# A change to a kernel

A Trainium2 kernel in raw Bass. Each change is traced through the code before it is run; then its result is given, and at the end why.

## The inputs

The reference program's inputs, by name, type and shape:

~~~text
x: float32 [4, 512, 512]
ctx_512: float32 [4, 512, 128]
L0_xattn_q_norm_w: float32 [512]
L0_xattn_k_norm_w: float32 [128]
L0_xattn_w_out: float32 [512, 512]
L0_ffn_W_router: float32 [512, 8]
L0_ffn_W_gate: float32 [512, 1376]
L0_ffn_W_up: float32 [512, 1376]
L0_ffn_W_down: float32 [1376, 512]
L0_ffn_sA_gate: float32 [512, 8]
L0_ffn_sB_gate: float32 [8, 1376]
L0_ffn_sA_up: float32 [512, 8]
L0_ffn_sB_up: float32 [8, 1376]
L0_ffn_sA_down: float32 [1376, 8]
L0_ffn_sB_down: float32 [8, 512]
L0_ffn_A_gate: float32 [8, 512, 8]
L0_ffn_B_gate: float32 [8, 8, 1376]
L0_ffn_A_up: float32 [8, 512, 8]
L0_ffn_B_up: float32 [8, 8, 1376]
L0_ffn_A_down: float32 [8, 1376, 8]
L0_ffn_B_down: float32 [8, 8, 512]
L0_ffn_expert_bias: float32 [8]
L1_xattn_W_k: float32 [128, 128]
L1_xattn_b_k: float32 [128]
L1_xattn_ln_gamma: float32 [512]
L1_xattn_ln_beta: float32 [512]
L1_ffn_router_w: float32 [64, 512]
L1_ffn_w_gate: float32 [64, 512, 192]
L1_ffn_w_up: float32 [64, 512, 192]
L1_ffn_w_down: float32 [64, 192, 512]
~~~

## The kernel

This version passes the check below. Parts that the changes do not touch are left out, as marked.

~~~python
import concourse.bass as bass
from concourse import mybir
F32 = mybir.dt.float32
F32R = mybir.dt.float32r
BF16 = mybir.dt.bfloat16
U32 = mybir.dt.uint32
ALU = mybir.AluOpType
ACT = mybir.ActivationFunctionType
AX = mybir.AxisListType.X
P = 128
B, T, C = 4, 512, 512
NT = T // P
KC = C // P
H, G = 16, 4
HPG = H // G
HD = C // H
CKV = G * HD
ROT = HD // 2
E0, R0 = 8, 8
LR = R0 * (E0 + 1)
# ... lines 21 to 25 left out
PJ = E0 + 2 * LRS
# ... lines 27 to 36 left out
NTOK = B * T
SB, GE = 8, 8
# ... lines 39 to 47 left out
HROW = C + E1
ABSENT = -3.0e38
EPS_LN, EPS_RMS, EPS_SIM = 1e-5, 1e-5, 1e-6
class Chain:
    def __init__(self, engine, sem, per, base=0):
        self.engine, self.sem, self.per, self.base, self.n = engine, sem, per, base, 0
# ... lines 54 to 57 left out
    def post(self, instruction):
        self.n += 1
        instruction.then_inc(self.sem, 1)
        return self.n
    def need(self, n):
        self.engine.wait_ge(self.sem, self.base + n)
    def end(self):
        assert self.n == self.per, (self.sem, self.n, self.per)
def build(nc, x, ctx_in, w, out, hx, acc):
    place = {"at": 16896}
    def sb(name, shape, dt=F32):
# ... lines 69 to 72 left out
        t = nc.alloc_sbuf_tensor_at(name, shape, dt, offset=place["at"])
# ... lines 74 to 76 left out
    def sem(name):
        return nc.alloc_semaphore(name)
    PS = nc.alloc_psum_tensor("PS", [P, 8 * 512], F32)
# ... lines 80 to 88 left out
    before = sb("before", [P, P], BF16)
# ... lines 90 to 95 left out
    AT = sb("AT", [P, NT, E1])
# ... lines 97 to 100 left out
    wq_bc = sb("wq_bc", [P, C])
    wkn_bc = sb("wkn_bc", [P, CKV])
    cq = sb("cq", [P, NT, HD])
    sq = sb("sq", [P, NT, HD])
    ck = sb("ck", [P, NT, HD])
    sk = sb("sk", [P, NT, HD])
    acL = sb("acL", [P, KC, PJ], F32R)
# ... lines 108 to 113 left out
    woH = sb("woH", [P, KC, C], F32R)
    woL = sb("woL", [P, KC, C], F32R)
    acat_base = place["at"]
    acH = sb("acH", [P, KC, PJ], F32R)
    bdH = sb("bdH", [LR, C], F32R)
    bdL = sb("bdL", [LR, C], F32R)
# ... lines 120 to 126 left out
    X = sb("X", [P, NT, C])
    xin_base = place["at"]
    XIN = sb("XIN", [P, NT, C])
    CTX = sb("CTX", [P, NT, CKV])
# ... lines 131 to 136 left out
    XN = sb("XN", [P, NT, C])
    qr_base = place["at"]
    QR = sb("QR", [P, NT, C])
    KR = sb("KR", [P, NT, CKV])
    FST6 = sb("FST6", [P, 2 * NT, 6])
    FMV = sb("FMV", [P, 2 * NT, 2])
# ... lines 143 to 149 stand in the diff
    KS = sb("KS", [P, NT, P])
# ... lines 151 to 157 stand in the diff
    UN = sb("UN", [P, T])
    OT = sb("OT", [P, 2, T])
    PSTEP, PHEAD = T - P, 3 * (T - P) + T
    PT = sb("PT", [P, HPG * PHEAD + T // 2])
    P3 = sb("P3", [P, HPG * T])
    P2 = sb("P2", [P, HPG * 3 * P])
    xtf_base = place["at"]
    XTF = sb("XTF", [P, KC, T])
    Y = XN
    attention_end = place["at"]
    def prob(t, n):
        base, tile = {3: (0, P3), 2: (0, P2), 1: (0, P3), 0: (2 * T, P3)}[t]
        width = (t + 1) * P
# ... lines 171 to 198 left out
    tail_base = place["at"]
    HN = sb("HN", [P, NT, HROW])
    SCR = sb("SCR", [P, 2 * NT * E1])
    SC, SR = (SCR[:, i * NT * E1:(i + 1) * NT * E1].rearrange("p (t e) -> p t e", t=NT) for i in range(2))
# ... lines 203 to 211 left out
    assert place["at"] <= low_base + 2048
    place["at"] = lg_base
    LOW01 = sb("LOW01", [P, E1, SB], BF16)
    place["at"] = lg_base
    OVER = sb("OVER", [P, C])
# ... lines 217 to 227 stand in the diff
        place["at"] = base
        WE += [sb(f"WE{len(WE) + i}", [P, ECOLS]) for i in range(n)]
    xg_base = place["at"]
    XG = [sb(f"XG{s}", [P, HROW]) for s in range(NX)]
# ... lines 232 to 244 left out
    for base, n in ((acat_base, NY - 2), (kvt_base, 2)):
        place["at"] = base
        YE += [sb(f"YE{len(YE) + i}", [P, C]) for i in range(n)]
    def cols(g, width, at=0, n=None):
        n = width if n is None else n
        return slice(g * width + at, g * width + at + n) if isinstance(g, int) else bass.ds(g * width + at, n)
# ... lines 251 to 269 left out
    S = {n: sem(n) for n in names}
    w_loaded = [sem("w_loaded0"), sem("w_loaded1")]
    M = {n: sem("m_" + n) for n in ("idx xgt_ps xgt_sb gu_ps sil wc hm_twice hm hmt_ps hmt_sb y_ps y_sb added".split())}
    scattered = [sem("scattered_even"), sem("scattered_odd")]
    acc_zeroed, combined = sem("acc_zeroed"), sem("combined")
    lists_loaded, spread_loaded, idx_ready = sem("lists_loaded"), sem("spread_loaded"), sem("idx_ready")
    expert_loaded = [sem(f"expert_loaded{s}") for s in range(NW)]
# ... lines 277 to 288 stand in the diff
    MAX_UNITS = [(3, 0, 2, 0, 512), (3, 2, 2, 1024, 512), (2, 0, 2, 0, 512), (2, 2, 2, 1024, 512),
                 (1, 0, 4, 0, 256), (0, 0, 4, 1024, 128)]
    UNIT_PROBS = [4 - 2, 4, 6, 8, 12, 16]
    FIRST_STACKS = (0, 1, 3, 2, 4)
    MU, GP = len(MAX_UNITS), NT * HPG
# ... lines 294 to 329 left out
    class Ring:
# ... lines 331 to 338 left out
        def turn(self, engine, *unit):
            engine.wait_ge(S["ring_ps"], 1 + self.base["ring_ps"] + self.at[unit] + 1)
        def wait_out(self, engine, at):
            by = self.order[at][-1]
            name = {"a": "ring_a", "d": "ring_d", "o": "o_ready"}[by]
            engine.wait_ge(S[name], 1 + self.base[name] + self.count(at, by))
# ... lines 345 to 349 left out
        def all_out(self, engine, units):
            for by, name in (("a", "ring_a"), ("d", "ring_d"), ("o", "o_ready")):
                counts = [self.count(self.at[unit], by) for unit in units if self.order[self.at[unit]][-1] == by]
                if counts:
                    engine.wait_ge(S[name], 1 + self.base[name] + max(counts))
# ... lines 355 to 371 left out
    with nc.Block() as block:
        @block.sync
        def _(sp):
# ... lines 375 to 387 left out
            for dst, src, n in ((gam, w["gamma"], T), (bet, w["beta"], T), (ebias, w["ebias"], E0)):
                sp.dma_start(dst[:, :], bcast(src, n)).then_inc(setup_loaded, 16)
            sp.wait_ge(setup_dve, 1)
# ... lines 391 to 396 left out
            for dst, src in LISTS:
                sp.dma_start(dst[(slice(None),) * len(src.shape)], src).then_inc(lists_loaded, 16)
            def load_expert(e, s):
                sp.dma_start(WE[s][:, :], w["we"][span(e, P), :]).then_inc(expert_loaded[s], 16)
            def feed(b):
# ... lines 402 to 434 left out
                sp.dma_start(rows(out[span(b, T), :], NT), X[:, :, :]).then_inc(S["out_stored"], 16)
# ... lines 436 to 448 left out
            sp.dma_start(rows(gate_cols, NT), HN[:, :, C:HROW]).then_inc(S["hx_stored"], 16)
# ... lines 450 to 457 left out
        def _(pool):
# ... lines 459 to 463 left out
            def front_power(fb, n):
                pool.wait_ge(S["f_in"], 1 + 2 * fb + n)
                if n == 1:
                    ins = pool.tensor_tensor(finv[:, :], fvar[:, :], mhalf[:, :], ALU.pow)
                else:
# ... lines 469 to 481 stand in the diff
                gstep(pool.tensor_copy(ks[:, :, :, 0, :].bitcast(F32R), kin))
# ... lines 483 to 489 stand in the diff
                alone(pool, "pool")
                pool.tensor_tensor(qs[:, :, 1, :, :], qin, qs[:, :, 0, :, :], ALU.subtract).then_inc(S["stack_ready"], 1)
            def stacks(gi, g, n0=0, n1=HPG):
                if n0 == 0:
                    stack_keys(gi, g)
                for n in range(n0, n1):
                    stack_query(gi, g, n)
                if n1 == HPG:
                    gstep.end()
            def first_group(fb):
                pool.wait_ge(S["q_ready"], 1 + NT * (fb + 1))
                pool.wait_ge(S["k_ready"], 1 + fb + 1)
# ... lines 502 to 510 stand in the diff
            def normed(b, n, dst, ready, t0=0, t1=NT):
                pool.wait_ge(S["norm_out"], 1 + NORMS * b + n)
                alone(pool, "pool")
                for t in range(t0, t1):
                    pool.tensor_scalar(dst[:, t, 0:C], X[:, t, :], MV[:, t, 0:1], sm[1][:, t:t + 1],
                                       ALU.subtract, ALU.mult).then_inc(S[ready], 1)
# ... lines 517 to 519 left out
            def split_output(a, g):
# ... lines 521 to 525 left out
                pool.tensor_tensor(OTL[:, row(g), :], OT[:, row(g % 2), :], OTH[:, row(g), :],
                                   ALU.subtract).then_inc(S["oT_lo"], 1)
            def ffn(b):
# ... lines 529 to 536 left out
                def hidden_tail(f, slot):
                    pool.wait_ge(S["hh_ready"], 1 + b * NF + f + 1)
                    pool.tensor_tensor(HL[slot][:, :], HID[:, :], HH[slot][:, :], ALU.subtract).then_inc(S["hl_ready"], 1)
# ... lines 540 to 543 left out
                def two_chunks(i):
                    for d in (1, 2):
# ... lines 546 to 550 left out
                        if f in FRONT_Q and not last:
                            front_q(b + 1, FRONT_Q.index(f))
                for i in range(NF // 2 - 1):
                    two_chunks(i)
                for f in (NF - 2, NF - 1):
                    hidden(f, f % 2)
# ... lines 557 to 567 stand in the diff
                a, turns = b + 1, ring(b + 1)
                ffn(b)
                pool.wait_ge(S["wg_lo"], 1 + (b + 1) * NF)
                pool.wait_ge(S["wd_lo"], 1 + (b + 1) * NF)
                first_group(a)
# ... lines 573 to 629 left out
            pool.dma_start(out[0:NTOK, :].rearrange("(a f) c -> a (f c)", f=NT),
                           acc[0:NTOK, :].rearrange("(a f) c -> a (f c)", f=NT),
                           accum_op=ALU.add, max_dma_last_dim=8192).then_inc(combined, 16)
# ... lines 633 to 642 stand in the diff
                    act.activation(([KST] + QST)[item][:, :], bank(bk), ACT.Copy).then_inc(S["stack_sb_a"], 1)
            def exps(a, g, i):
                gi = a * G + g
                t, n0, nh, at, width = MAX_UNITS[i]
                act.wait_ge(S["s_max"], 1 + MU * gi + i + 1)
                for n in range(n0, n0 + nh):
                    c0, c = at + (n - n0) * width, t * HPG + n
                    act.activation(prob(t, n), PS[:, c0:c0 + (t + 1) * P], ACT.Exp, bias=NM[:, c:c + 1],
                                   accum_out=SSUM[:, c:c + 1]).then_inc(S["p_ready"], 1)
            def attention(a, turns, b):
                tail = b is not None
                def turned(g, t, n0, nh=1):
                    turns.turn(act, "P", g, t, n0, nh)
                    src = bank(turns.bank("P", g, t, n0, nh), 0, nh * (t + 1) * P)
                    src = src.rearrange("p (n j q) -> p n j q", n=nh, q=P) if nh > 1 else src.rearrange(
                        "p (j q) -> p j q", q=P)
                    act.activation(prob_T(t, n0, nh), src, ACT.Copy).then_inc(S["ring_a"], 1)
                def stack(g, item, dst):
                    turns.turn(act, "stack", g, item)
                    act.activation(dst[:, :], bank(turns.bank("stack", g, item)), ACT.Copy).then_inc(S["ring_a"], 1)
                def normed_T(name, t):
                    turns.turn(act, name, t)
                    act.activation(XTF[:, :, t * P:(t + 1) * P], bank(turns.bank(name, t)).rearrange(
                        "p (k q) -> p k q", k=KC), ACT.Copy).then_inc(S["ring_a"], 1)
                def similarity(t):
                    turns.turn(act, "sim", t)
                    act.activation(Y[:, t, :], bank(turns.bank("sim", t)), ACT.Copy).then_inc(S["ring_a"], 1)
# ... lines 670 to 673 left out
                def unload(g):
                    act.wait_ge(S["pv_ps"], 1 + a * G + g + 1)
                    act.wait_ge(S["o_ready"], 1 + a * G + g)
                    act.activation(UN[:, :], bank(6), ACT.Copy).then_inc(S["out_sb"], 1)
                exps(a, 0, 0)
                exps(a, 0, 1)
                for g in range(G):
# ... lines 681 to 719 left out
                    turned(g, 1, 2, 2)
                    if tail and g == 2:
                        exp_y(3)
                    if tail and g == 3:
                        normed_T("xT4", 2)
# ... lines 725 to 730 stand in the diff
                        turns.turn(act, "o1")
                        act.activation(OT1[:, :], bank(turns.bank("o1")), ACT.Copy,
                                       scale=float(C) ** -0.5).then_inc(S["ring_a"], 1)
                unload(G - 1)
                act.wait_ge(S["o_ready"], 1 + G * (a + 1))
                act.activation(OTH[:, G - 1, :], OT[:, (G - 1) % 2, :], ACT.Copy).then_inc(S["oT_last_hi"], 1)
# ... lines 737 to 739 left out
            def keys_values(a):
                act.wait_ge(S["ctxT_ps"], 1 + a + 1)
                act.activation(UN[:, :], bank(0), ACT.Copy).then_inc(S["ctxT_sb"], 1)
                act.wait_ge(S["kvT_ps"], 1 + a + 1)
                act.activation(KVT[:, :], bank(0), ACT.Identity, bias=bk_col[:, 0:1]).then_inc(S["kv_act"], 1)
                act.wait_ge(S["kv_ps"], 1 + a + 1)
                act.activation(KV[:, :, :], bank(0).rearrange("p (t d) -> p t d", t=NT),
                               ACT.Copy).then_inc(S["kv_row"], 1)
            def ffn(b):
                N0, N1 = NF // 2 + 1, NF // 2
                def wg_hi(f, slot, loads):
                    act.wait_ge(w_loaded[slot], 16 * loads)
                    act.activation(WHI[slot][:, 0:WD], WRAW[slot][:, 0:WD], ACT.Copy).then_inc(S["wg_hi"], 1)
                act.wait_ge(S["op_ps"], 1 + NT * b + 1)
                wg_hi(0, 0, b * N0 + 1)
                def normed(t):
                    act.activation(XN[:, t, :], X[:, t, :], ACT.Identity, bias=sm[4][:, t:t + 1],
                                   scale=sm[1][:, t:t + 1]).then_inc(S["xn_ready"], 1)
                def turned(t):
                    act.wait_ge(S["xT_ps"], 1 + NT * b + t + 1)
                    act.activation(XTH[:, :, t * P:(t + 1) * P], bank(TURNED_BANK[t]).rearrange(
                        "p (k q) -> p k q", k=KC), ACT.Copy).then_inc(S["xT_hi"], 1)
# ... lines 762 to 770 left out
                act.activation(r8[0][:, :, :], projected[:, :, 0:E0], ACT.Exp, scale=-1.0).then_inc(S["sig_ready"], 1)
                def wd_hi(slot):
                    act.activation(WHI[slot][:, WD:WSPLIT], WRAW[slot][:, WD:WSPLIT], ACT.Copy).then_inc(S["wd_hi"], 1)
# ... lines 774 to 789 left out
                for h in range(2):
                    act.wait_ge(S["lx_ps"], 1 + 2 * b + h + 1)
                    act.activation(LX1[0:RE, h, :], bank(6 + h, parts=RE), ACT.Copy).then_inc(S["lx_hi"], 1)
                    act.activation(LX2[:, h, :], bank(6 + h, parts=LRS), ACT.Copy).then_inc(S["lx_hi"], 1)
                act.wait_ge(S["wxT_ps"], 1 + b + 1)
                act.activation(WXT[:, :], bank(3, parts=LR), ACT.Copy).then_inc(S["wxT_sb"], 1)
# ... lines 796 to 802 left out
                act.activation(LDH[:, :], LD[:, :], ACT.Copy).then_inc(S["ld_hi"], 1)
            def last_tail(b):
                for t in range(NT):
                    act.wait_ge(S["xT3_ps"], 1 + t + 1)
                    act.activation(XTF[:, :, t * P:(t + 1) * P], bank(t).rearrange("p (k q) -> p k q", k=KC),
                                   ACT.Copy).then_inc(S["xT3_sb"], 1)
                act.wait_ge(S["o1_ps"], 1 + 1)
                act.activation(OT1[:, :], bank(4), ACT.Copy, scale=float(C) ** -0.5).then_inc(S["o1_sb"], 1)
                for t in range(NT):
                    act.wait_ge(S["y_ready"], 1 + NT * b + t + 1)
                    act.activation(Y[:, t, :], Y[:, t, :], ACT.Exp, bias=nmx[:, t:t + 1],
                                   accum_out=ssum[:, t:t + 1]).then_inc(S["e_ready"], 1)
                for t in range(NT):
# ... lines 816 to 821 stand in the diff
            for b in range(B - 1):
                ffn(b)
                first_group(b + 1)
# ... lines 825 to 829 left out
            for t in range(NT):
                act.wait_ge(S["low_01"], 1 + t + 1)
                act.activation(LOW4[1][t][:, :, :], LOW4[0][t][:, :, :], ACT.Copy,
                               scale=numbers[:, 1:2]).then_inc(S["low_ready"], 1)
                act.activation(LOW4[2][t][:, :, :], LOW4[0][t][:, :, :], ACT.Copy,
                               scale=float(NTOK - T + t * P)).then_inc(S["low_ready"], 1)
            def gathered_T(e, u):
                act.wait_ge(M["xgt_ps"], 1 + e + 1)
                act.wait_ge(M["gu_ps"], 1 + e - 1 if not isinstance(e, int) or e > 1 else 1)
                act.activation(XGT[u][:, :, :], bank(u).rearrange("p (k q) -> p k q", k=KC),
                               ACT.Copy).then_inc(M["xgt_sb"], 1)
# ... lines 841 to 844 left out
            def expert_out(e, s):
# ... lines 846 to 848 left out
                act.activation(YE[s % NY][:, :].rearrange("p (h c) -> p h c", h=2),
                               PS[:, 5 * 512:7 * 512].rearrange("p (h c) -> p h c", h=2)[:, :, 0:CH], ACT.Copy).then_inc(M["y_sb"], 1)
# ... lines 851 to 863 left out
        def _(dve):
            step = Chain(dve, S["dve_step"], None)
            gstep = Chain(dve, S["g_dve"], DVE_G)
            fstep = Chain(dve, S["f_dve"], KSTEPS["f_dve"])
            def sig(instruction, name, value):
# ... lines 869 to 875 stand in the diff
                for i in range(2 * NT):
                    ins = dve.bn_stats(FST6[:, i, :], CTX[:, i, :] if i < NT else XIN[:, i - NT, :])
                    if i < 2 * NT - 1:
                        ins.then_inc(S["f_dve"], 1)
                        fstep.n += 1
                    else:
                        fstep(ins)
                for i in range(2 * NT):
                    alone(dve, "dve")
                    ins = dve.bn_aggr(FMV[:, i, :], FST6[:, i, :])
                    if i < 2 * NT - 1:
                        ins.then_inc(S["f_dve"], 1)
                        fstep.n += 1
                    else:
                        fstep(ins)
                fstep(dve.tensor_tensor(fscale[:, :], FMV[:, 0:NT, 0], FMV[:, 0:NT, 0], ALU.mult))
                fstep(dve.tensor_tensor(fscale[:, :], fscale[:, :], FMV[:, 0:NT, 1], ALU.add))
# ... lines 893 to 903 stand in the diff
                return ap.rearrange("p (h d) -> p h d", d=HD)[:, :, a:z]
            def front_q(fb, t, qab=(QA, QB)):
                sc, mn = fscale[:, t:t + 1], FMV[:, NT + t, 0:1]
                def turned(dst, a0, a1, table, b0, b1):
                    return dve.scalar_tensor_tensor(out=heads(dst, b0, b1), in0=heads(XW, a0, a1), scalar=sc,
                                                    in1=table[:, t, b0:b1].unsqueeze(1).broadcast_to([P, H, b1 - b0]),
                                                    op0=ALU.mult, op1=ALU.mult)
                fstep(dve.scalar_tensor_tensor(out=XW, in0=XIN[:, t, :], scalar=mn, in1=wq_bc[:, :], op0=ALU.subtract,
# ... lines 912 to 918 stand in the diff
                def turned(dst, a0, a1, table, b0, b1):
                    return dve.tensor_tensor(groups(dst, b0, b1), groups(XW, a0, a1),
                                             table[:, :, b0:b1].unsqueeze(2).broadcast_to([P, NT, G, b1 - b0]), ALU.mult)
                fstep(dve.tensor_tensor(per_row, CTX[:, :, :], finv[:, 0:NT].unsqueeze(2).broadcast_to([P, NT, CKV]),
                                        ALU.mult))
                fstep(dve.tensor_tensor(per_row, per_row, wkn_bc[:, :].unsqueeze(1).broadcast_to([P, NT, CKV]), ALU.mult))
                fstep(turned(QA, 0, HD, ck, 0, HD))
                fstep(turned(QB, ROT, HD, sk, 0, ROT))
                fstep(turned(QB, 0, ROT, sk, ROT, HD))
                sig(dve.tensor_tensor(KR[:, :, :].rearrange("p t c -> p (t c)"), QA, QB, ALU.add), "k_ready", fb + 1)
            setup = Chain(dve, setup_dve, None)
# ... lines 930 to 951 stand in the diff
                sig(dve.tensor_scalar(sm[0][:, t0:t1], MV[:, t0:t1, 1], eps, None, ALU.add), "norm_in", NORMS * b + n)
            def aggregate(t0=0, t1=NT):
                alone(dve, "dve")
                for t in range(t0, t1):
                    n = step.post(dve.bn_aggr(MV[:, t, :], ST6[:, t, :]))
                step.need(n)
            def stats(tile, make, name, first):
                for t in range(NT + 1):
                    if t < NT:
                        make(t)
                    if t > 0:
                        dve.wait_ge(S[name], 1 + first + t)
# ... lines 964 to 966 left out
            def normed(b, n, dst, ready, t0=0, t1=NT):
                inverse_root(b, n)
                for t in range(t0, t1):
                    dve.tensor_scalar(dst[:, t, 0:C], X[:, t, :], MV[:, t, 0:1], sm[1][:, t:t + 1],
                                      ALU.subtract, ALU.mult).then_inc(S[ready], 1)
# ... lines 972 to 986 left out
            def x3(t):
                dve.scalar_tensor_tensor(out=X[:, t, :], in0=Y[:, t, :], scalar=sm[2][:, t:t + 1],
                                         in1=X[:, t, :], op0=ALU.mult, op1=ALU.add).then_inc(S["x3_ready"], 1)
            def stats_x3(b, t):
                dve.wait_ge(S["x3_ready"], 1 + NT * b + t + 1)
# ... lines 992 to 997 stand in the diff
                    dve.wait_ge(S["s_ps"], 1 + MU * gi + i + 1)
                    src = PS[:, at:at + nh * width].rearrange("p (n k) -> p n k", n=nh)[:, :, 0:(t + 1) * P]
                    dve.tensor_reduce(NM[:, t * HPG + n0:t * HPG + n0 + nh], src, AX, ALU.max,
                                      negate=True).then_inc(S["s_max"], 1)
                def turned(g, t, n0, nh=1):
                    turns.turn(dve, "P", g, t, n0, nh)
                    src = bank(turns.bank("P", g, t, n0, nh), 0, nh * (t + 1) * P)
                    src = src.rearrange("p (n j q) -> p n j q", n=nh, q=P) if t == 1 else src.rearrange(
                        "p (j q) -> p j q", q=P)
                    dve.tensor_copy(prob_T(t, n0, nh), src).then_inc(S["ring_d"], 1)
                def stack(g, item, dst):
                    turns.turn(dve, "stack", g, item)
                    dve.tensor_copy(dst[:, :], bank(turns.bank("stack", g, item))).then_inc(S["ring_d"], 1)
                def divisors(g):
# ... lines 1012 to 1015 left out
                    dve.tensor_copy(RDB[:, :, :], RD[:, :].unsqueeze(2).broadcast_to(
                        [P, NT * HPG, HD])).then_inc(S["sums_inv"], 1)
                def normalise(g):
# ... lines 1019 to 1024 left out
                    dve.tensor_tensor(OT[:, g % 2, :], bank(turns.bank("inverse", g)), UN[:, :],
                                      ALU.mult).then_inc(S["o_ready"], 1)
                def stats_y(t):
                    turns.out(dve, "sim", t)
                    return step.post(dve.bn_stats(ST6[:, t, :], Y[:, t, :]))
                gstep.base, gstep.n = a * G * DVE_G, 0
                scaled, shifted, n = [0] * NT, [0] * NT, 0
                maximum(0, 0)
# ... lines 1033 to 1040 stand in the diff
                        x3(3)
                        n = stats_x3(b, 0)
                    maximum(g, 3)
                    if y:
                        scaled[1] = scale_y(1, Y[:, 1, :])
# ... lines 1046 to 1064 left out
                    if y:
                        peak_y(0, shifted[0])
                        shifted[1] = shift_y(1, scaled[1])
                    maximum(g, 5)
                    if y:
                        peak_y(1, shifted[1])
# ... lines 1071 to 1076 stand in the diff
                        peak_y(2, shifted[2])
                        shifted[3] = shift_y(3, scaled[3])
                    if x:
# ... lines 1080 to 1084 left out
                    if tail and g == 1:
                        n = stats_y(1)
                    if y:
# ... lines 1088 to 1093 stand in the diff
                    divisors(g)
                    if y:
                        divide_y(b, 0, 2)
                        x3(0)
                    turned(g, 0, 0, 4)
# ... lines 1099 to 1145 left out
            def positions(b, bk):
                dve.wait_ge(S["pos_ps"], 1 + b + 1)
                whole, rest = AT[:, :, :].bitcast(U32), SC[:, :, :].bitcast(U32)
# ... lines 1149 to 1156 left out
            def high(t, dst):
# ... lines 1158 to 1183 left out
            def last_list():
# ... lines 1185 to 1190 left out
                parts = bank(7).rearrange("p (g e c) -> p g e c", g=E1 // GE, c=SB)
# ... lines 1192 to 1223 left out
            def ffn(b):
                last = b == B - 1
                def turned_rest(t):
                    dve.wait_ge(S["xT_hi"], 1 + NT * b + t + 1)
                    sl = slice(t * P, (t + 1) * P)
# ... lines 1229 to 1300 left out
                fdone = KSTEPS["f_dve"] - 3 * NT - 5
                def two_chunks(i):
                    for d in (1, 2):
# ... lines 1304 to 1308 left out
                        if f == 3 and not last:
                            front_scales(b + 1)
                        if b > 0:
# ... lines 1312 to 1318 stand in the diff
                    two_chunks(i)
                chunk(NF - 2, 1)
# ... lines 1321 to 1327 stand in the diff
                chunk(NF - 1, 0, last=True)
                if b > 0:
                    list_step(b - 1, NF - 1)
# ... lines 1331 to 1335 left out
                def x2(t):
                    dve.wait_ge(S["ffn_ps"], 1 + NT * b + t + 1)
                    dve.tensor_tensor(X[:, t, :], bank(4 + t), X[:, t, :], ALU.add).then_inc(S["x2_ready"], 1)
                stats(row_x, x2, "x2_ready", NT * b)
                variances(b, 3, EPS_LN)
            def last_tail(b):
# ... lines 1342 to 1344 left out
                scaled, shifted = [scale_y(t, bank(t)) for t in range(NT)], [0] * NT
# ... lines 1346 to 1362 left out
                normed(b, 5, HN, "xn4_ready")
                dve.wait_ge(S["lgt_ps"], 1 + b + 1)
                gates_begin(b, bank(4, 0, NT * E1).rearrange("p (t e) -> p t e", t=NT))
# ... lines 1366 to 1371 stand in the diff
                attention(b + 1, ring(b + 1), b)
                after_attention(b + 1)
            ffn(B - 1)
            last_tail(B - 1)
            def gated(e, s, r):
# ... lines 1377 to 1381 left out
                dve.scalar_tensor_tensor(out=HM[u][:, F1:2 * P], in0=SL[u][:, P:F1], scalar=WC[u][:, 0:1],
                                         in1=bank(2 + u, F1 + P, 2 * F1), op0=ALU.mult,
                                         op1=ALU.mult).then_inc(M["hm_twice"], 1)
                dve.scalar_tensor_tensor(out=HM[u][:, 0:F1], in0=SL[u][:, :], scalar=WC[u][:, 0:1],
                                         in1=bank(2 + u, F1, 2 * F1), op0=ALU.mult,
                                         op1=ALU.mult).then_inc(M["hm"], 1)
# ... lines 1388 to 1401 left out
        def _(pe):
# ... lines 1403 to 1413 left out
            def scores(gi, i):
                t, n0, nh, at, width = MAX_UNITS[i]
# ... lines 1416 to 1420 left out
                masks(at, nh, width, t * P).then_inc(S["s_ps"], 1)
            def first_group(fb):
                for item, bk in enumerate(FIRST_STACKS):
                    pe.wait_ge(S["stack_ready"], 1 + 5 * G * fb + item + 1)
                    if bk == 4 and fb > 0:
                        pe.wait_ge(S["x2_ready"], 1 + NT * (fb - 1) + 1)
                    for t in range(NT):
                        mm = pe.transpose(bank(bk, t * P, (t + 1) * P), ([KS] + QS)[item][:, t, :], ident[:, :])
                    mm.then_inc(S["stack_T"], 1)
                pe.wait_ge(S["stack_sb_a"], 1 + 5 * fb + 3)
                scores(fb * G, 0)
                pe.wait_ge(S["stack_sb_a"], 1 + 5 * fb + 5)
                scores(fb * G, 1)
                if fb > 0:
                    pe.wait_ge(S["x2_ready"], 1 + NT * fb)
            def attention(a, turns, b):
# ... lines 1437 to 1443 left out
                def turn(g, t, n0, nh=1):
                    first = {3: 0, 2: 4, 1: 8, 0: 12}[t]
                    pe.wait_ge(S["p_ready"], 1 + GP * (a * G + g) + first + n0 + nh)
# ... lines 1447 to 1561 left out
                def projected_out(t, k0, k1):
                    sl = slice(t * P, (t + 1) * P)
                    for k in range(k0, k1):
                        mm = three(bank(2 + t), (OTH[:, k, sl], OTL[:, k, sl]), (woH[:, k, :], woL[:, k, :]),
# ... lines 1566 to 1571 stand in the diff
                    projected_out(t, 0, KC - 1)
                pe.wait_ge(S["ctxT_sb"], 1 + a + 1)
                pe.matmul(bank(0), wk[:, :], UN[:, :], start=True, stop=True).then_inc(S["kvT_ps"], 1)
# ... lines 1575 to 1633 left out
            def ffn(b):
                def turned(t):
                    pe.wait_ge(S["xn_ready"], 1 + NT * b + t + 1)
                    for k in range(KC):
                        mm = pe.transpose(bank(TURNED_BANK[t], k * P, (k + 1) * P), XN[:, t, k * P:(k + 1) * P],
                                          ident[:, :])
                    mm.then_inc(S["xT_ps"], 1)
                def projection(t):
                    pe.wait_ge(S["xT_lo"], 1 + NT * b + t + 1)
                    sl = slice(t * P, (t + 1) * P)
# ... lines 1644 to 1658 left out
                def weights(f, slot, h, k0=0, k1=KC):
                    hi, lo = WHI[slot], WLO[slot]
                    for k in range(k0, k1):
                        c0 = k * 2 * P + h * P
                        three(half_bank(f, h), (hi[:, c0:c0 + P], lo[:, c0:c0 + P]), (XTH[:, k, :], XTL[:, k, :]),
                              k == 0, False)
                def lora(f, slot, h):
                    c0 = WB1 + h * P
# ... lines 1667 to 1705 left out
                def down(f, slot):
# ... lines 1707 to 1711 left out
                    for t in range(NT):
                        sl = slice(t * P, (t + 1) * P)
# ... lines 1714 to 1754 left out
                for t in range(NT):
                    sl = slice(t * P, (t + 1) * P)
# ... lines 1757 to 1760 left out
                for t in range(NT):
                    sl = slice(t * P, (t + 1) * P)
# ... lines 1763 to 1793 left out
            pe.wait_ge(setup_loaded, SETUP_LOADED)
# ... lines 1795 to 1843 left out
                    gathered_T(e + 1, (s + 1) % NW, r + (s + 1) // NW)
                expert_out(e - 1, (s - 1) % NW, r if s else r - 1)
            experts(pe, expert, 1, E1)
# ... lines 1847 to 1853 stand in the diff
    c = {}
    c["ident"] = np.eye(P, dtype=np.float32)
    bf = mybir.dt.np(BF16)
# ... lines 1857 to 1872 left out
    scale = float(HD) ** -0.5
# ... lines 1874 to 1932 left out
~~~

## The check

Each version is built for the chip and then run in the instruction-level simulator with its race detector on. The run must end, and the outputs must be finite and agree with the reference within bounds. A version can fail by a data race, a semaphore race, a deadlock, NaN or inf, wrong values, a read of memory that it has not written, or a refusal by the build. The simulator fills memory that was never written with NaN and refuses most reads of bytes that still belong to an earlier tile.

## Change 1, to the kernel above

~~~diff
--- before.py
+++ after.py
@@ -143,7 +143,6 @@
     fvar, finv = sb("fvar", [P, 2 * NT]), sb("finv", [P, 2 * NT])
     fvar2, fscale, fms = sb("fvar2", [P, NT]), sb("fscale", [P, NT]), sb("fms", [P, NT])
     XW, QA, QB = XN[:, 0, :], XN[:, 1, :], XN[:, 2, :]
-    FIRST_QAB = ((QA, QB), (X[:, 0, :], X[:, 1, :]))
     region = place["at"]
     OTH = sb("OTH", [P, KC, T], F32R)
     OTL = sb("OTL", [P, KC, T], F32R)
@@ -151,7 +150,6 @@
     QS = [sb(f"QS{n}", [P, NT, P]) for n in range(HPG)]
     KST = sb("KST", [P, T], F32R)
     QST = [sb(f"QST{n}", [P, T], F32R) for n in range(HPG)]
-    setup_base = place["at"]
     NM = sb("NM", [P, NT * HPG])
     SSUM = sb("SSUM", [P, NT * HPG])
     RD = sb("RD", [P, NT * HPG])
@@ -217,11 +215,13 @@
     place["at"] = lists_base
     SPREAD = sb("SPREAD", [P, SB, P])
     assert place["at"] <= tables_base
-    place["at"] = setup_base
+    place["at"] = xtf_base
     wo_raw = sb("wo_raw", [P, KC, C])
+    assert place["at"] <= attention_end
+    place["at"] = tail_base + HROW * 4
     ac_raw = sb("ac_raw", [P, KC, PJ])
     bd_raw = sb("bd_raw", [LR, C])
-    assert place["at"] <= attention_end
+    assert place["at"] <= tail_base + NT * HROW * 4
     ZR = HN[:, 0, :]
     WE = []
     for base, n in ((tables_base, 4), (xin_base, 1), (qr_base, 1), (region, NW - 6)):
@@ -277,12 +277,17 @@
     gathered = [sem(f"gathered{s}") for s in range(NX)]
     LISTS = [(before, w["before"]), (ones, w["ones"]), (steps_of, w["steps_of"]), (numbers, w["numbers"]),
              (same, w["same"])]
-    tables_loaded, setup_loaded, setup_dve, setup_act = (sem(n) for n in (
-        "tables_loaded", "setup_loaded", "setup_dve", "setup_act"))
+    tables_loaded, setup_loaded, setup_dve, setup_act, setup_pool = (sem(n) for n in (
+        "tables_loaded", "setup_loaded", "setup_dve", "setup_act", "setup_pool"))
     CONSTANTS = [(ident, w["ident"]), (identb, w["identb"]), (mask_qk, w["mask_qk"]),
                  (wk, w["wk"]), (low_rows, w["low_rows"]),
                  (rw, w["rw"]), (wo_raw, w["wo"]), (ac_raw, w["acat"]), (bd_raw, w["bdown"])]
     SETUP_LOADED = 16 * (len(CONSTANTS) + 4)
+    def front_base(fb):
+        return KSTEPS["f_dve"] * fb + KSTEPS["f_more"]
+    def first_columns(g):
+        return slice(g * P, (g + 1) * P)
+    QUERY_ROWS, KEYS_HIGH, SPLITS = 4, 5, 13
     DVE_G, POOL_G = KSTEPS["g_dve"], KSTEPS["g_pool"]
     def alone(engine, name):
         engine.sem_inc(S["alone_" + name], 1)
@@ -469,13 +474,13 @@
                     ins = pool.tensor_tensor(fms[:, :], fvar2[:, :], mhalf[:, 0:NT], ALU.pow)
                 ins.then_inc(S["f_out"], 1)
             def front_q(fb, t, qab=(QA, QB)):
-                pool.wait_ge(S["qab_ready"], 1 + NT * fb + t + 1)
+                pool.wait_ge(S["qab_ready"], 1 + NT * (fb - 1) + t + 1)
                 if not isinstance(t, int):
                     alone(pool, "pool")
                 pool.tensor_tensor(QR[:, row(t), :], qab[0].unsqueeze(1), qab[1].unsqueeze(1), ALU.add).then_inc(S["q_ready"], 1)
             gstep = Chain(pool, S["g_pool"], POOL_G)
             def stack_keys(gi, g):
-                gstep.base, gstep.n = gi * POOL_G, 0
+                gstep.base, gstep.n = (gi - 1) * POOL_G, 0
                 kin = KR[:, :, cols(g, HD)].unsqueeze(2).broadcast_to([P, NT, 2, HD])
                 ks = KS[:, :, :].rearrange("p t (r s d) -> p t r s d", r=2, s=2)
                 alone(pool, "pool")
@@ -483,7 +488,7 @@
                 alone(pool, "pool")
                 pool.tensor_tensor(ks[:, :, :, 1, :], kin, ks[:, :, :, 0, :], ALU.subtract).then_inc(S["stack_ready"], 1)
             def stack_query(gi, g, n):
-                gstep.base, gstep.n = gi * POOL_G, n + 1
+                gstep.base, gstep.n = (gi - 1) * POOL_G, n + 1
                 qin = QR[:, :, cols(g, P, n * HD, HD)].unsqueeze(2).broadcast_to([P, NT, 2, HD])
                 qs = QS[n][:, :, :].rearrange("p t (s r d) -> p t s r d", r=2, s=2)
                 gstep(pool.tensor_copy(qs[:, :, 0, :, :].bitcast(F32R), qin))
@@ -502,9 +507,6 @@
                 stacks(fb * G, 0)
             front_power(0, 1)
             front_power(0, 2)
-            for t in range(NT):
-                front_q(0, t, FIRST_QAB[t % len(FIRST_QAB)])
-            first_group(0)
             def power(b, n, t0=0, t1=NT):
                 pool.wait_ge(S["norm_in"], 1 + NORMS * b + n)
                 pool.tensor_tensor(sm[1][:, t0:t1], sm[0][:, t0:t1], mhalf[:, t0:t1], ALU.pow).then_inc(S["norm_out"], 1)
@@ -557,11 +559,18 @@
                     hidden_tail(f, f % 2)
             turns = ring(0)
             pool.wait_ge(S["stack_T"], 1 + 5)
+            pool.wait_ge(S["k_ready"], 1 + 1)
+            pool.wait_ge(S["q_ready"], 1 + 2)
             stacks(1, 1)
             for g in range(2, G):
                 turns.turn(pool, "stack", g - 1, 4)
+                pool.wait_ge(S["q_ready"], 1 + g + 1)
                 stacks(g, g)
                 split_output(0, g - 2)
+            for i, (low, raw, high) in enumerate(((bdL, bd_raw, bdH), (acL, ac_raw, acH), (woL, wo_raw, woH))):
+                pool.wait_ge(setup_act, SPLITS + i + 1)
+                whole = (slice(None),) * len(low.shape)
+                pool.tensor_tensor(low[whole], raw[whole], high[whole], ALU.subtract).then_inc(setup_pool, 1)
             split_output(0, G - 2)
             first_norm(0)
             for b in range(B - 1):
@@ -633,10 +642,29 @@
             pool.wait_ge(combined, 16)
         @block.scalar
         def _(act):
-            act.wait_ge(setup_loaded, SETUP_LOADED)
-            for dst, src in ((woH, wo_raw), (acH, ac_raw)):
-                act.activation(dst[:, :, :], src[:, :, :], ACT.Copy).then_inc(setup_act, 1)
-            act.activation(bdH[:, :], bd_raw[:, :], ACT.Copy).then_inc(setup_act, 1)
+            def query_rows(t, c0, c1):
+                act.activation(X[:, t, c0:c1], XIN[:, t, c0:c1], ACT.Identity, bias=fvar2[:, t:t + 1],
+                               scale=fscale[:, t:t + 1]).then_inc(setup_act, 1)
+            def first_stacks():
+                act.wait_ge(S["f_dve"], FIRST["scaled"])
+                for t in range(NT):
+                    query_rows(t, 0, P)
+                act.activation(KS[:, :, :].rearrange("p t (r s d) -> p t r s d", r=2, s=2)[:, :, :, 0, :].bitcast(F32R),
+                               KR[:, :, cols(0, HD)].unsqueeze(2).broadcast_to([P, NT, 2, HD]),
+                               ACT.Copy).then_inc(setup_act, 1)
+                for t in range(NT):
+                    query_rows(t, P, C)
+                act.wait_ge(S["q_ready"], 1 + 1)
+                for n in range(HPG):
+                    qin = QR[:, :, cols(0, P, n * HD, HD)].unsqueeze(2).broadcast_to([P, NT, 2, HD])
+                    qs = QS[n][:, :, :].rearrange("p t (s r d) -> p t s r d", r=2, s=2)
+                    act.activation(qs[:, :, 0, :, :].bitcast(F32R), qin, ACT.Copy).then_inc(setup_act, 1)
+            def weights_high(i):
+                if i == 0:
+                    act.wait_ge(setup_loaded, SETUP_LOADED)
+                high, raw = ((bdH, bd_raw), (acH, ac_raw), (woH, wo_raw))[i]
+                whole = (slice(None),) * len(high.shape)
+                act.activation(high[whole], raw[whole], ACT.Copy).then_inc(setup_act, 1)
             def first_group(fb):
                 for item, bk in enumerate(FIRST_STACKS):
                     act.wait_ge(S["stack_T"], 1 + 5 * fb + item + 1)
@@ -725,6 +753,9 @@
                         normed_T("xT4", 3)
                     if g < G - 1:
                         stack(g + 1, 4, QST[3])
+                    if not tail and g < G - 1:
+                        weights_high(g)
+                    if g < G - 1:
                         exps(a, g + 1, 0)
                         exps(a, g + 1, 1)
                     if tail and g == 0:
@@ -816,6 +847,7 @@
                     act.wait_ge(S["xT4_ps"], 1 + t + 1)
                     act.activation(XTF[:, :, t * P:(t + 1) * P], bank(4 + t).rearrange("p (k q) -> p k q", k=KC),
                                    ACT.Copy).then_inc(S["xT4_sb"], 1)
+            first_stacks()
             first_group(0)
             attention(0, ring(0), None)
             keys_values(0)
@@ -869,7 +901,7 @@
                 instruction.then_inc(S[name], 1)
                 dve.wait_ge(S[name], 1 + value)
             def front_norms(fb):
-                fstep.base, fstep.n = fb * KSTEPS["f_dve"], 0
+                fstep.base, fstep.n = front_base(fb) if fb else 0, 0
                 dve.wait_ge(S["ctx_loaded"], 16 * (fb + 1))
                 dve.wait_ge(S["x_loaded"], 16 * (fb + 1))
                 alone(dve, "dve")
@@ -893,11 +925,12 @@
                 fstep(dve.tensor_scalar(fvar[:, 0:NT], fscale[:, :], EPS_RMS, None, ALU.add))
                 sig(dve.tensor_scalar(fvar[:, NT:2 * NT], FMV[:, NT:2 * NT, 1], EPS_LN, None, ALU.add),
                     "f_in", 2 * fb + 1)
-            def front_scales(fb):
+            def front_scales(fb, meanwhile=lambda: None):
                 dve.wait_ge(S["f_out"], 1 + 2 * fb + 1)
                 fstep(dve.tensor_tensor(fscale[:, :], finv[:, NT:2 * NT], finv[:, NT:2 * NT], ALU.mult))
                 fstep(dve.tensor_tensor(fscale[:, :], fscale[:, :], FMV[:, NT:2 * NT, 1], ALU.mult))
                 sig(dve.tensor_scalar(fvar2[:, :], fscale[:, :], EPS_RMS, None, ALU.add), "f_in", 2 * fb + 2)
+                meanwhile()
                 dve.wait_ge(S["f_out"], 1 + 2 * fb + 2)
                 fstep(dve.tensor_tensor(fscale[:, :], finv[:, NT:2 * NT], fms[:, :], ALU.mult))
             def heads(ap, a, z):
@@ -912,7 +945,7 @@
                                                op1=ALU.mult))
                 fstep(turned(qab[0], 0, HD, cq, 0, HD))
                 fstep(turned(qab[1], ROT, HD, sq, 0, ROT))
-                sig(turned(qab[1], 0, ROT, sq, ROT, HD), "qab_ready", NT * fb + t + 1)
+                sig(turned(qab[1], 0, ROT, sq, ROT, HD), "qab_ready", NT * (fb - 1) + t + 1)
             def front_k(fb):
                 groups = lambda ap, a, z: ap.rearrange("p (t g d) -> p t g d", t=NT, d=HD)[:, :, :, a:z]
                 per_row = XW.rearrange("p (t c) -> p t c", t=NT)
@@ -930,22 +963,63 @@
             setup(dve.memset(ZR[:, :], 0.0))
             setup(dve.memset(zrow[:, :], 0.0))
             setup(dve.memset(mhalf[:, :], -0.5))
+            def per_tile(table, b0, b1, n):
+                return table[:, :, b0:b1].unsqueeze(2).broadcast_to([P, NT, n, b1 - b0])
+            def first_keys(c0, c1, spare):
+                n, width = (c1 - c0) // HD, NT * (c1 - c0)
+                raw, ka, kb = (sp[:, 0:width].rearrange("p (t c) -> p t c", t=NT) for sp in spare)
+                def parts(ap, a, z):
+                    return ap.rearrange("p t (g d) -> p t g d", d=HD)[:, :, :, a:z]
+                def turned(dst, a0, a1, table, b0, b1):
+                    return dve.tensor_tensor(parts(dst, b0, b1), parts(raw, a0, a1), per_tile(table, b0, b1, n), ALU.mult)
+                fstep(dve.tensor_tensor(raw, CTX[:, :, c0:c1], finv[:, 0:NT].unsqueeze(2).broadcast_to([P, NT, c1 - c0]),
+                                        ALU.mult))
+                fstep(dve.tensor_tensor(raw, raw, wkn_bc[:, c0:c1].unsqueeze(1).broadcast_to([P, NT, c1 - c0]), ALU.mult))
+                fstep.post(turned(ka, 0, HD, ck, 0, HD))
+                fstep.post(turned(kb, ROT, HD, sk, 0, ROT))
+                fstep(turned(kb, 0, ROT, sk, ROT, HD))
+                return dve.tensor_tensor(KR[:, :, c0:c1], ka, kb, ALU.add)
+            first = [sp.rearrange("p (t c) -> p t c", t=NT) for sp in (XW, QA, QB)]
+            def first_turned(dst, a0, a1, table, b0, b1):
+                def parts(ap, a, z):
+                    return ap.rearrange("p t (h d) -> p t h d", d=HD)[:, :, :, a:z]
+                return dve.tensor_tensor(parts(dst, b0, b1), parts(first[0], a0, a1), per_tile(table, b0, b1, HPG),
+                                         ALU.mult)
+            def first_query(g, part):
+                sl = first_columns(g)
+                if part == 0:
+                    fstep(dve.tensor_tensor(first[0], X[:, :, sl], wq_bc[:, sl].unsqueeze(1).broadcast_to([P, NT, P]),
+                                            ALU.mult))
+                    fstep.post(first_turned(first[1], 0, HD, cq, 0, HD))
+                else:
+                    fstep.post(first_turned(first[2], ROT, HD, sq, 0, ROT))
+                    fstep(first_turned(first[2], 0, ROT, sq, ROT, HD))
+                    sig(dve.tensor_tensor(QR[:, :, sl], first[1], first[2], ALU.add), "q_ready", g + 1)
+            def low_keys():
+                dve.wait_ge(setup_act, KEYS_HIGH)
+                ks = KS[:, :, :].rearrange("p t (r s d) -> p t r s d", r=2, s=2)
+                dve.tensor_tensor(ks[:, :, :, 1, :], KR[:, :, cols(0, HD)].unsqueeze(2).broadcast_to([P, NT, 2, HD]),
+                                  ks[:, :, :, 0, :], ALU.subtract).then_inc(S["stack_ready"], 1)
+            def low_query(n):
+                dve.wait_ge(setup_act, KEYS_HIGH + NT + n + 1)
+                qs = QS[n][:, :, :].rearrange("p t (s r d) -> p t s r d", r=2, s=2)
+                dve.tensor_tensor(qs[:, :, 1, :, :], QR[:, :, cols(0, P, n * HD, HD)].unsqueeze(2).broadcast_to(
+                    [P, NT, 2, HD]), qs[:, :, 0, :, :], ALU.subtract).then_inc(S["stack_ready"], 1)
             front_norms(0)
+            setup.need(setup.n)
             dve.wait_ge(tables_loaded, 16 * 6)
-            front_scales(0)
-            setup.need(setup.n)
-            for t in range(NT):
-                if t >= len(FIRST_QAB):
-                    dve.wait_ge(S["q_ready"], 1 + t - len(FIRST_QAB) + 1)
-                front_q(0, t, FIRST_QAB[t % len(FIRST_QAB)])
-            dve.wait_ge(S["q_ready"], 1 + NT - 1)
-            front_k(0)
-            fstep.end()
+            front_scales(0, lambda: fstep(first_keys(0, HD, [XN[:, 3, i * P:(i + 1) * P] for i in range(3)])))
+            fstep(dve.scalar_tensor_tensor(out=fvar2[:, :], in0=FMV[:, NT:2 * NT, 0], scalar=-1.0, in1=fscale[:, :],
+                                           op0=ALU.mult, op1=ALU.mult))
+            assert fstep.n == FIRST["scaled"], fstep.n
+            dve.wait_ge(setup_act, QUERY_ROWS)
+            first_query(0, 0)
+            low_keys()
+            first_query(0, 1)
+            for n in range(HPG):
+                low_query(n)
+            sig(first_keys(HD, CKV, (XW, QA, QB)), "k_ready", 1)
             dve.wait_ge(setup_loaded, SETUP_LOADED)
-            dve.wait_ge(setup_act, 3)
-            setup(dve.tensor_tensor(woL[:, :, :], wo_raw[:, :, :], woH[:, :, :], ALU.subtract))
-            setup(dve.tensor_tensor(acL[:, :, :], ac_raw[:, :, :], acH[:, :, :], ALU.subtract))
-            setup(dve.tensor_tensor(bdL[:, :], bd_raw[:, :], bdH[:, :], ALU.subtract))
             def inverse_root(b, n):
                 dve.wait_ge(S["norm_out"], 1 + NORMS * b + n)
             def variances(b, n, eps, t0=0, t1=NT):
@@ -992,6 +1066,11 @@
                 return step.post(dve.bn_stats(ST6[:, t, :], X[:, t, :]))
             def attention(a, turns, b):
                 tail = b is not None
+                def query_part(g, part):
+                    if not tail and g < G:
+                        if part == 0:
+                            dve.wait_ge(setup_act, SPLITS - HPG)
+                        first_query(g, part)
                 def maximum(g, i):
                     gi = a * G + g
                     t, n0, nh, at, width = MAX_UNITS[i]
@@ -1033,8 +1112,12 @@
                 maximum(0, 1)
                 for g in range(G):
                     y, x = tail and g == 2, tail and g == 3
+                    if g == 0:
+                        query_part(1, 0)
                     maximum(g, 2)
                     turned(g, 3, 0)
+                    if g == 0:
+                        query_part(1, 1)
                     if y:
                         scaled[0] = scale_y(0, Y[:, 0, :])
                     if x:
@@ -1071,6 +1154,7 @@
                         shifted[2] = shift_y(2, scaled[2])
                     if g < G - 1:
                         stack(g + 1, 1, QST[0])
+                    query_part(g + 2, 0)
                     if tail and g == 1:
                         n = stats_y(0)
                     if y:
@@ -1088,6 +1172,7 @@
                         peak_y(3, shifted[3])
                     if g < G - 1:
                         stack(g + 1, 3, QST[2])
+                    query_part(g + 2, 1)
                     turned(g, 1, 0, 2)
                     if tail and g == 1:
                         n = stats_y(2)
@@ -1312,7 +1397,7 @@
                             list_step(b - 1, f)
                         if f in FRONT_Q and not last:
                             t = FRONT_Q.index(f)
-                            fstep.base, fstep.n = (b + 1) * KSTEPS["f_dve"] + fdone + t * 3, 0
+                            fstep.base, fstep.n = front_base(b + 1) + fdone + t * 3, 0
                             dve.wait_ge(S["q_ready"], 1 + NT * (b + 1) + t)
                             front_q(b + 1, t)
                 for i in range(NF // 2 - 1):
@@ -1321,7 +1406,7 @@
                 if b > 0:
                     list_step(b - 1, NF - 2)
                 if not last:
-                    fstep.base, fstep.n = (b + 1) * KSTEPS["f_dve"], fdone + 3 * NT
+                    fstep.base, fstep.n = front_base(b + 1), fdone + 3 * NT
                     dve.wait_ge(S["q_ready"], 1 + NT * (b + 2))
                     front_k(b + 1)
                     fstep.end()
@@ -1366,6 +1451,7 @@
                 gates_rest(b)
                 last_list()
             attention(0, ring(0), None)
+            assert fstep.n == KSTEPS["f_dve"] + KSTEPS["f_more"], fstep.n
             after_attention(0)
             for b in range(B - 1):
                 ffn(b)
@@ -1566,6 +1652,8 @@
                                    k == 0, k == KC - 1)
                     return mm
                 pe.wait_ge(S["oT_lo"], 1 + (G - 1) * (a + 1))
+                if a == 0:
+                    pe.wait_ge(setup_pool, 3)
                 for t in range(NT - 1):
                     if t == 1:
                         inverse(G - 1)
@@ -1847,7 +1935,8 @@
             expert_T(E1 - 1, (E1 - 1) % NW)
             expert_out(E1 - 1, (E1 - 1) % NW, (E1 - 1) // NW)
 BY_DMA = {"x_loaded", "ctx_loaded", "hx_stored", "out_stored", "dve_step", "g_dve", "g_pool", "f_dve"}
-KSTEPS = {"f_dve": 39, "g_dve": 1, "g_pool": 5}
+KSTEPS = {"f_dve": 39, "f_more": 11, "g_dve": 1, "g_pool": 5}
+FIRST = {"scaled": 29}
 def shape_constants():
     import numpy as np
     p = np.arange(P)
~~~

### Trace

1. The hunks, in order.
- `FIRST_QAB` and `setup_base` go. `wo_raw` moves to `xtf_base`; `ac_raw` and `bd_raw` move into HN rows 1 to 3.
- New semaphore `setup_pool`, `front_base`, `first_columns`, and counts 4, 5, 13.
- Pool: `qab_ready` and `g_pool` counts are shifted; front 0 and group 0 are removed; q/k waits and three low-weight subtractions are added.
- ACT: `first_stacks` writes X, KS and QS highs; `weights_high` runs inside attention 0.
- DVE: `front_scales` takes a `meanwhile`; `first_keys`, `first_query`, `low_keys`, `low_query` and `query_part` are new; `f_dve` bases change.
- PE: waits for `setup_pool` 3. KSTEPS gains `f_more`, and FIRST appears.

2. Space. XTF is 4*512*4 = 8192 bytes per partition, and `wo_raw` is the same, so it ends exactly at `attention_end`. HN rows 1 to 3 give at least 3*512*4 = 6144 bytes. `bd_raw` takes 2048. `ac_raw` takes 16*PJ; LRS is in a left-out line, but an assert guards the sum. ZR is HN row 0 and is not touched by the raws.

3. Who else uses those bytes early? XTF is written by `normed_T`, whose printed calls sit under `tail`, and by `last_tail`. HN is written in tails. Attention 0 has `b` None, so neither is written there. Other overlays of `xtf_base` stand in left-out lines; nothing printed touches it before the raws are consumed.

4. Does `f_dve` agree with its constants? `front_norms` gives 8 stats + 8 aggregates + 2 + 1 = 19. `front_scales` adds 2, giving 21. The `meanwhile` has 2 fsteps, 2 posts, 1 fstep and the outer one, giving 27. Then `fscale` 28 and `fvar2` 29, equal to `FIRST["scaled"]`. `first_query(0)` adds 4, giving 33; the remaining keys add 5, giving 38, and their sum goes to `k_ready`. Groups 1 to 3 add 12, giving 50 = 39 + 11. `front_base(1)` is 50 and `front_base(2)` is 89, so later fronts follow without a gap. Each later front counts 22 + 12 + 5 = 39, and `fstep.end()` holds. `f_dve` is in `BY_DMA`, whose printed waits carry no initial 1, so ACT's bare 29 fits.

5. `setup_act`: four row pieces (1..4), the KS high (5), four remaining pieces (6..9), four QS highs (10..13), three weights (14..16). DVE waits 4, 5, 10..13, and `SPLITS - HPG` = 9 before it reads columns 128 and up. Pool waits 14, 15, 16 in the order bd, ac, wo; `weights_high` uses the same order for g = 0, 1, 2. The counts fit.

6. `q_ready`: DVE signals 1, 2, 3, 4; Pool waits 1+2 for group 1, 1+3 for group 2, 1+4 for group 3. Front 1 starts from 1+4, as `NT * (b + 1) + t` asks. `qab_ready` starts at value 1 for front 1 on both sides. `g_pool` for gi = 1 has base 0; for gi = 4 it has base 15 after groups 1 to 3, and 15 were posted. `stack_ready` gets 1 + 4 = 5 from DVE; Pool adds the sixth only after `stack_T` 1+5, which needs those five. Two engines increment it, but in a closed order.

7. Does `fvar2` race? Pool's pow reads it before `f_out` 2, and DVE waits for that before writing the bias form. ACT reads it only after step 29. DVE rewrites it in front 1, after its wait for `setup_act` 9. The arithmetic is `x*s - mean*s`, then wq and rotation tables, the same product as before in another association.

8. Scratch. The first keys use XN row 3 in pieces of 4*32 = 128 columns, three of them, 384 of 512. The later keys use 4*96 = 384 columns in rows 0 to 2, and the queries use 4*128 = 512. Could the unawaited QA post be overtaken? The DRAIN gives no read-after-write safety, as the Trainium skill's "VectorE: DVE Perf Modes" states. Part 1's final fstep waits for the highest count before `ADD` reads QA and QB, and the strict FIFO queue makes that count cover the earlier posts. XW is rewritten only after that wait. In attention 0, Y over XN is unused.

9. X as scratch: ACT fills it for attention 0, and DVE reads group 3 columns at loop g = 1. Printed writers of X are `x3` in tails and `x2` in ffn, both later. Old group columns of QR are read by Pool while DVE writes other columns; the bytes are disjoint.

10. Deadlock at the start? ACT waits `f_dve` 29, which needs DVE, Pool's two powers and the loads that DVE waits for. DVE waits 4 and 5 from ACT, signals `q_ready` 1, and ACT then writes the QS highs for DVE's lows. No cycle there. In the loop, `q_ready` 2 comes after `maximum(0, 2)` and `turned(0, 3, 0)`. A cycle would need a stack unit of group 1 before P(0,3,0) in the ring. The ring order is left out; DVE's printed order puts its stacks much later. `q_ready` 3 comes after `stack(1, 3)`, whose Pool data needs only `q_ready` 2. `q_ready` 4 comes after `stack(2, 3)` likewise.

11. Weights. ACT's first `weights_high` waits `SETUP_LOADED`. Pool subtracts after each high and reads the raws; PE waits `setup_pool` 3 before `projected_out` in attention 0, and its ffn reads of acL and bdL follow on PE. Pool's three waits stand before `split_output(0, G - 2)`; ACT reaches `weights_high(2)` at the end of g = 2 and needs splits 0 and 1 at most, already issued. The ACT, DVE and Pool operands are SBUF, with no PSUM for Pool. KS and QS views have three free dims. The removed `setup` subtractions leave no printed `setup_dve` wait beyond 3.

12. Weighing. Every printed count closes. The riskiest new access is DVE's `first_query(g, 0)` reading X written by ACT, closed by `dve.wait_ge(setup_act, SPLITS - HPG)`. What remains is the unseen ring order and the unseen overlays of the raw tiles. A pass is the forecast, with deadlock or overlap as the lesser chance.

Verdict before the run: it passes the check (chance of passing: 76 in 100).

### Result

The version passed the check. It also gave the right result on a Trainium2 chip.

## Why change 1 passed

A near version deadlocked:

~~~text
DeadlockException: Deadlock detected!
simulate(): machine quiescent with 29 timeline(s) still parked — deadlock:
  core 0 I-1155: parked on SemWait { wait: SyncWait { sync_type: semaphore, id: 132, ant_name: Some("o_ready"), wait_mode: sem_ge_imm, wait_value: Some(6), wait_reg: None }, receive_overhead_ns: 8 }
  core 0 I-2625: parked on SemWait { wait: SyncWait { sync_type: semaphore, id: 126, ant_name: Some("ring_ps"), wait_mode: sem_ge_imm, wait_value: Some(87), wait_reg: None }, receive_overhead_ns: 8 }
[cut]
~~~

From that version to this one:

~~~diff
--- before.py
+++ after.py
@@ -756,4 +756,5 @@
                     if not tail and g < G - 1:
                         weights_high(g)
+                    if g < G - 1:
                         exps(a, g + 1, 0)
                         exps(a, g + 1, 1)
~~~

The easiest place to break is ACT's loop in `attention`. The change puts `weights_high(g)` under `if not tail and g < G - 1:`, between `stack(g + 1, 4, QST[3])` and the two `exps` calls. The weights belong to attention 0 only, but every attention needs the exponentials. The second `if g < G - 1:` reopens the old condition, so `exps(a, g + 1, 0)` and `exps(a, g + 1, 1)` still run when `tail` is true.

The near version lacks that line, so both calls fall under `not tail`. Attention 0 is unaffected. In attention 1, the first two units of groups 1 to 3 are never exponentiated: 4 of the 16 `p_ready` increments per group are missing. PE's `turn` waits for `1 + GP * (a * G + g) + first + n0 + nh`, a count that then falls short.

The message fits. `o_ready` 6 is the initial 1 plus four groups of attention 0 plus group 0 of attention 1, so the stop lies in the first attention with a tail. Which instruction is parked there is not printed. `unload` at a = 1, g = 1 waits for the same value, but only after `pv_ps` for group 1, so it is probably another wait for group 0's output. The `ring_ps` wait at 87 is likely downstream; the ring order is not printed. The deciding rule comes from the code: a `wait_ge` needs its increments issued.

The trace in hindsight. The forecast rests on the count checks of steps 4 to 6 and the start-up order of step 10. Recounted, they hold: 29 steps at "scaled", 50 = 39 + 11 for the first front, 16 `setup_act` increments, and 15 `g_pool` posts before group 4.

The trace missed the re-guarded `exps` calls. Step 1 mentions only `weights_high`, and no step asks whether tail attentions still issue them, so its reasons close only part of the real risk.

Steps 3 and 10 rested on left-out overlays and ring order, and step 11's account of what ACT needs from the splits rested on left-out lines too. The clean run settles these for the simulator, and the correct chip result supports them there.

To carry over. When a call for one case is inserted into a shared conditional block, check the guard of each statement after it for the other case, and count the increments those statements owe, here `p_ready` in attentions with a tail.
